# A change to a kernel

A Trainium2 kernel in raw Bass. Each change is traced through the code before it is run; then its result is given, and at the end why.

## The inputs

The reference program's inputs, by name, type and shape:

~~~text
x: float32 [16, 256, 512]
ctx_2048: float32 [16, 256, 512]
L0_attn_Wq: float32 [512, 512]
L0_attn_bq: float32 [512]
L0_attn_Wk: float32 [512, 512]
L0_attn_bk: float32 [512]
L0_attn_Wv: float32 [512, 512]
L0_attn_bv: float32 [512]
L0_attn_Wo: float32 [512, 512]
L0_attn_bo: float32 [512]
L0_attn_slopes: float32 [16]
L0_xattn_ssm_kernel: float32 [32, 512]
L0_xattn_D: float32 [32]
L0_ffn_router_gate: float32 [8, 512]
L0_ffn_expert_gate_up: float32 [8, 512, 512]
L0_ffn_expert_down: float32 [8, 256, 512]
~~~

## The kernel

This version passes the check below. Parts that the changes do not touch are left out, as marked.

~~~python
from contextlib import ExitStack
import concourse.bass as bass
from concourse import mybir
F32 = mybir.dt.float32
F32R = mybir.dt.float32r
BF16 = mybir.dt.bfloat16
I32 = mybir.dt.int32
U32 = mybir.dt.uint32
ALU = mybir.AluOpType
ACT = mybir.ActivationFunctionType
AX_X = mybir.AxisListType.X
P = 128
# ... lines 13 to 17 left out
def wait_apart(engine, semaphore, value, passed):
    engine.wait_ge(semaphore, value)
    engine.sem_inc(passed, 1)
# ... lines 21 to 33 left out
        last = pool.tensor_tensor(out, out, scratch, ALU.mult)
# ... lines 35 to 38 left out
def build_decoder(nc, x, ctx_t, wq_t, bq, wk_t, bk, wv_t, bv, wo_t, bo, slopes,
                  ssm_kernel, ssm_d, router_t, gate_up, down, out):
    B, T, E = x.shape
    H = slopes.shape[0]
    DH = E // H
    TT = T // P
    EC = E // P
    NT = B * TT
    HPC = P // DH
    Q_SCALE = DH ** -0.5
    SH = ssm_kernel.shape[0]
# ... lines 50 to 55 left out
    with ExitStack() as whole:
        def sem(name):
            return whole.enter_context(nc.semaphore(name))
        def sbuf(name, shape, dt=F32, scope=whole):
            return scope.enter_context(nc.sbuf_tensor(name, shape, dt))
        def psum(name, shape, scope):
            return scope.enter_context(nc.psum_tensor(name, shape, F32))
        passed = sem("passed")
# ... lines 64 to 84 left out
        kernel_pad = nc.dram_tensor("kernel_pad", [SH, P + E], F32)
# ... lines 86 to 93 left out
        with ExitStack() as scope:
            def sb(name, shape, dt=F32):
                return sbuf(name, shape, dt, scope)
            WEIGHT_BUFS = 2
            wq, wk, wv = [[sb(f"{name}_{part}", [P, EC, E], F32R) for part in ("hi", "lo")]
                          for name in ("wq", "wk", "wv")]
            xn_t = [sb(f"xn_t_{part}", [P, EC, T], F32R) for part in ("hi", "lo")]
            q_hi, q_lo, k_hi, k_lo = [sb(name, [P, EC, T], F32R) for name in ("q_hi", "q_lo", "k_hi", "k_lo")]
            x_in = [sb(f"x_in{i}", [P, TT, E]) for i in range(2)]
            xn = sb("xn", [P, TT, E])
            x1_stats_of = sb("x1_stats_of", [P, TT, 6])
            x1_moments_of = sb("x1_moments_of", [P, TT, 2])
            stats = sb("stats", [P, TT, 6])
            moments = sb("moments", [P, TT, 2])
            rstd = sb("rstd", [P, TT])
            x_mid = [sb(f"x_mid{i}", [P, TT, E]) for i in range(2)]
# ... lines 110 to 116 stand in the diff
            dist_neg = sb("dist_neg", [P, T + P])
            alibi = [sb(f"alibi{i}", [P, T + P]) for i in range(2)]
            kernel_row = sb("kernel_row", [SH, P + E])
            d_col = sb("d_col", [SH, 1])
            q_stack = sb("q_stack", [3 * DH, HPC, EC, T], F32R)
            k_stack = sb("k_stack", [3 * DH, HPC, EC, T], F32R)
            v = [sb(f"v{i}", [P, TT, E]) for i in range(2)]
# ... lines 124 to 136 left out
            o_norm = sb("o_norm", [P, HPC, T])
            o_t = [sb(f"o_t_{part}", [P, EC, T], F32R) for part in ("hi", "lo")]
# ... lines 139 to 148 left out
            small_load = sem("small_load")
            kernel_store = sem("kernel_store")
# ... lines 151 to 155 left out
            kernel_ready = sem("kernel_ready")
            stats_ready = sem("stats_ready")
            moments_ready = sem("moments_ready")
            rstd_ready = sem("rstd_ready")
            rstd_step = sem("rstd_step")
            xn_ready = sem("xn_ready")
            bias_added = sem("bias_added")
            xt_done = sem("xt_done")
            xt_kept = sem("xt_kept")
            q_done = sem("q_done")
            q_kept = sem("q_kept")
            k_done = sem("k_done")
            k_kept = sem("k_kept")
            v_done = sem("v_done")
            v_kept = sem("v_kept")
            inv_spread = sem("inv_spread")
            inv_kept = sem("inv_kept")
            inv_wide_ready = sem("inv_wide_ready")
            o_hi_kept = sem("o_hi_kept")
            o_lo_kept = sem("o_lo_kept")
            wo_done = sem("wo_done")
            x1_ready = sem("x1_ready")
            x1_stats = sem("x1_stats")
            x1_aggregated = sem("x1_aggregated")
            x1_moments = sem("x1_moments")
            x1_rstd_step = sem("x1_rstd_step")
            scores_ready = sem("scores_ready")
# ... lines 183 to 188 left out
            o_kept = sem("o_kept")
            def after(k, par):
                return (k, 1) if par == 0 else (k + 1, 0)
            def before(k, par):
                return (k, 0) if par == 1 else (k - 1, 1)
            def batch(k, par):
                return k * 2 + par
# ... lines 196 to 215 stand in the diff
                def load_x(k, par):
                    b = batch(k, par)
                    if not (isinstance(k, int) and k == 0):
                        sp.wait_ge(xn_ready, b * TT - TT)
                        sp.wait_ge(bias_added, b * TT - TT)
                    sp.dma_start(x_in[par][:], x_tiles[:, ds(b * TT, TT), :]).then_inc(x_load[par], 16)
                def store_x1(k, par):
                    b = batch(k, par)
                    sp.wait_ge(x1_ready, b * TT + TT)
                    sp.dma_start(x1_tiles[:, ds(b * TT, TT), :], x_mid[par][:]).then_inc(x1_stored[par], 16)
# ... lines 226 to 228 left out
                for src in (wq_t, wk_t, wv_t, wo_t):
                    for half in range(2):
                        if n >= WEIGHT_BUFS:
                            sp.wait_ge(w_ready, n + 1 - WEIGHT_BUFS)
                        if src is wo_t:
                            by_quad = src.rearrange("(c r d) f -> c d r f", c=EC, r=HPC)
                            for c in range(EC):
                                sp.dma_start(w_in[n % WEIGHT_BUFS][c * DH:c * DH + DH, :, :],
                                             by_quad[c][:, 2 * half:2 * half + 2, :]).then_inc(w_load[n % WEIGHT_BUFS], 16)
                        else:
                            sp.dma_start(w_in[n % WEIGHT_BUFS][:],
                                         src.rearrange("(h c p) f -> h p c f", h=2, p=P)[half])\
                                .then_inc(w_load[n % WEIGHT_BUFS], 16)
# ... lines 242 to 257 stand in the diff
                    sp.wait_ge(stack_load[r], B * STACK_LOADS)
                for par in range(2):
                    sp.wait_ge(x1_stored[par], GB // 2 * 16)
# ... lines 261 to 263 left out
                for par in range(2):
                    store_x1(B // 2 - 1, par)
                for par in range(2):
                    sp.wait_ge(x1_stored[par], B // 2 * 16)
                sp.wait_ge(kernel_store, 16)
            @block.gpsimd
            def _(pool):
# ... lines 271 to 275 left out
                pool.memset(kernel_row[:, 0:P], 0.0).then_inc(kernel_ready, 1)
# ... lines 277 to 279 left out
                def rstd_of(k, par):
                    wait_apart(pool, moments_ready, batch(k, par) * TT + TT, passed)
                    reciprocal_sqrt(pool, rstd[:], moments[:, :, 1], var_eps[:, 0:TT], newton[:, 0:TT], rstd_step,
# ... lines 283 to 313 stand in the diff
                    if not is_first(k, par):
                        wait_apart(pool, inv_spread, b * 2, passed)
                    for tt in range(TT):
# ... lines 317 to 332 stand in the diff
                reciprocal_sqrt(pool, all_rstd[:, 0:GT], all_moments[:, 0:GT, 1], var_eps[:, 0:GT], newton[:, 0:GT],
# ... lines 334 to 345 stand in the diff
                                last = pe.transpose(ps_proj[:, half, c * T + tt * P:c * T + tt * P + P],
# ... lines 347 to 356 stand in the diff
                    for e in range(EC):
                        for w_part, x_part in PARTS:
                            last = pe.matmul(ps_proj[:, half, c * T:c * T + T], w[w_part][:, e, f * P:f * P + P],
                                             xn_t[x_part][:, e, :], start=(e == 0 and w_part == x_part == 0),
                                             stop=(e == EC - 1 and w_part == 1))
                    if c == 1:
                        last.then_inc(done, 1)
                def token_rows(rows, w, tt, piece):
                    for e in (2 * piece, 2 * piece + 1):
                        for x_part, w_part in PARTS:
                            last = pe.matmul(ps_proj[:, tt, :], rows[x_part][:, e, tt * P:tt * P + P], w[w_part][:, e, :],
# ... lines 368 to 393 stand in the diff
                def scores(k, par, h):
                    b = batch(k, par)
                    r, c = h // EC, h % EC
                    if c == 0:
                        pe.wait_ge(stack_load[r], b * STACK_LOADS + STACK_LOADS)
                    if not is_first(k, par, h):
                        pe.wait_ge(max_ready, head(k, par, h) - 1)
# ... lines 401 to 403 left out
                    last.then_inc(scores_ready, 1)
                def probs_transposes(k, par, h):
                    pe.wait_ge(probs_ready, head(k, par, h) + 1)
# ... lines 407 to 413 left out
                def pv(k, par, r):
                    b = batch(k, par)
                    if r == 0:
                        pe.wait_ge(v_kept, b * TT + TT)
                    if r % 2 == 0 and not is_first(k, par):
                        pe.wait_ge(o_kept, b * 2 - 1 + r // 2)
                    for parity in range(2):
                        pe.wait_ge(probs_t_kept[parity], b * (H // 2) + (r + 1) * (HPC // 2))
                    for jt in range(TT):
                        for c in range(EC):
                            h = r * EC + c
                            features = slice(HEADS[h] * DH, HEADS[h] * DH + DH)
# ... lines 426 to 498 stand in the diff
                        f = 2 * half + c
                        dve.wait_ge(q_kept, n + (2 + c))
                        dve.scalar_tensor_tensor(q_lo[:, f, :], ps_proj[:, half, c * T:c * T + T], bq_col[:, f:f + 1],
                                                 q_hi[:, f, :], ALU.add, ALU.subtract).then_inc(q_kept, 1)
                def keep_k_lo(k, par, half):
                    n = batch(k, par) * (2 * EC) + half * 4
                    for c in range(2):
                        f = 2 * half + c
# ... lines 507 to 515 stand in the diff
                    dve.tensor_scalar(alibi[h % 2][:], dist_neg[:], slope_scaled[:, HEADS[h]:HEADS[h] + 1], None,
                                      ALU.mult).then_inc(alibi_ready, 1)
                def score_max(k, par, h):
                    g = head(k, par, h)
                    if not is_first(k, par, h):
                        dve.wait_ge(probs_ready, g - 1)
                    dve.wait_ge(alibi_ready, g + 1)
                    wait_apart(dve, scores_ready, g + 1, passed)
# ... lines 524 to 528 left out
                def keep_probs_t(k, par, h):
                    g = head(k, par, h)
                    dve.wait_ge(probs_t_ready, g + 1)
                    if not (is_first(k, par) and h < 2 * EC):
                        dve.wait_ge(pv_ready, quad(k, par, h // EC) - 1)
                    dve.tensor_copy(probs_t[h % (2 * HPC)][:], ps_probs_t[h % 2][:]).then_inc(probs_t_kept[h % 2], 1)
                def invert_sums(k, par):
                    b = batch(k, par)
                    dve.wait_ge(probs_ready, b * H + H)
                    dve.reciprocal(inv_sum[:], row_sum[par][:]).then_inc(inv_ready, 1)
                def normalise_o(k, par):
                    b = batch(k, par)
                    for half in range(2):
                        dve.wait_ge(pv_ready, b * HPC + 2 * half + 2)
                        dve.wait_ge(inv_kept, b * 2 + (half + 1))
# ... lines 544 to 576 stand in the diff
                            score_max(*nxt, 0)
                        if h + 2 < H:
# ... lines 579 to 611 stand in the diff
                def split_lo(n):
                    w, half = halves[n]
# ... lines 614 to 628 stand in the diff
                dve.wait_ge(alibi_step, 2)
                dve.tensor_tensor(dist_neg[:], dist_neg[:], dist[:], ALU.min).then_inc(alibi_step, 1)
                dve.tensor_scalar(slope_scaled[:], slope_row[:], 1 / Q_SCALE, None, ALU.mult).then_inc(alibi_step, 1)
                dve.tensor_tensor(kernel_row[:, P:P + 1], kernel_row[:, P:P + 1], d_col[:],
                                  ALU.add).then_inc(kernel_ready, 2)
                for half in range(2):
                    keep_q_lo(0, 0, half)
                split_lo(4)
# ... lines 637 to 644 stand in the diff
                head_alibi(0, 0, 0)
                head_alibi(0, 0, 1)
                score_max(0, 0, 0)
                dve.wait_ge(free_rows_store, 16)
                steps(dve, step)
                last = (B // 2 - 1, 1)
                if H - 1 in VECTOR_HEADS:
                    keep_probs_t(*last, H - 1)
                invert_sums(*last)
                normalise_o(*last)
# ... lines 655 to 670 stand in the diff
                        for r in range(HPC):
                            act.wait_ge(stack_load[r], batch(k, par) * STACK_LOADS)
                    if half:
                        act.wait_ge(q_kept, batch(k, par) * (2 * EC) + 4)
                    for c in range(2):
                        f = 2 * half + c
                        act.activation(q_hi[:, f, :], ps_proj[:, half, c * T:c * T + T], ACT.Identity,
                                       bias=bq_col[:, f:f + 1]).then_inc(q_kept, 1)
                def keep_k_hi(k, par, half):
                    act.wait_ge(k_done, batch(k, par) * 2 + (half + 1))
                    if half == 0 and not is_first(k, par):
                        for r in range(HPC):
                            act.wait_ge(stack_load[r], batch(k, par) * STACK_LOADS)
                    if half:
                        act.wait_ge(k_kept, batch(k, par) * (2 * EC) + 4)
                    for c in range(2):
                        f = 2 * half + c
                        act.activation(k_hi[:, f, :], ps_proj[:, half, c * T:c * T + T], ACT.Identity,
                                       bias=bk_col[:, f:f + 1]).then_inc(k_kept, 1)
                def exponentials(k, par, h):
# ... lines 691 to 694 left out
                    for tt in range(TT):
                        last = act.activation(probs[h % 2][:, tt, :], neg_scores[h % 2][:, tt, :], ACT.Exp,
                                              bias=neg_max[par][:, h, tt:tt + 1], scale=-1.0,
                                              accum_out=row_sum[par][:, tt, h:h + 1])
                    last.then_inc(probs_ready, 1)
                def keep_probs_t(k, par, h):
                    g = head(k, par, h)
                    act.wait_ge(probs_t_ready, g + 1)
                    if not (is_first(k, par) and h < 2 * EC):
                        act.wait_ge(pv_ready, quad(k, par, h // EC) - 1)
                    act.activation(probs_t[h % (2 * HPC)][:], ps_probs_t[h % 2][:], ACT.Copy).then_inc(probs_t_kept[h % 2], 1)
                def keep_inverses(k, par):
                    for half in range(2):
                        act.wait_ge(inv_spread, batch(k, par) * 2 + (half + 1))
# ... lines 709 to 719 stand in the diff
                            keep_probs_t(*prev, H - 1)
                        if h and h - 1 not in VECTOR_HEADS:
                            keep_probs_t(k, par, h - 1)
                        if h + 1 < H:
# ... lines 724 to 744 stand in the diff
                def split_hi(n):
                    w, half = halves[n]
                    act.wait_ge(w_load[n % WEIGHT_BUFS], n // WEIGHT_BUFS * 16 + (EC * 16 if w is wo else 16))
                    act.activation(w[0][:, 2 * half:2 * half + 2, :], w_in[n % WEIGHT_BUFS][:], ACT.Copy)\
# ... lines 749 to 764 stand in the diff
                act.wait_ge(w_ready, 8)
                act.wait_ge(free_rows_store, 16)
                act.wait_ge(alibi_step, 4)
                steps(act, step)
                if H - 1 not in VECTOR_HEADS:
                    keep_probs_t(B // 2 - 1, 1, H - 1)
                keep_inverses(B // 2 - 1, 1)
# ... lines 772 to 781 left out
            def sb(name, shape, dt=F32):
                return sbuf(name, shape, dt, scope)
# ... lines 784 to 861 left out
                def x_transposes(g, k, par):
                    n = k * 2 + (par + g * GB)
                    pe.wait_ge(c_xn, n * TT + TT)
                    pe.wait_ge(c_xt_kept, n + (1 - 2 + XT_START))
                    for c in range(EC):
                        for tt in range(TT):
                            last = pe.transpose(ps_y[par][:, c, tt * P:tt * P + P], xn_g[par][:, tt, c * P:c * P + P],
                                                ident[:])
                    last.then_inc(c_xt_done, 1)
# ... lines 871 to 920 left out
                def normalise(g, k, par):
                    n = k * 2 + (par + g * GB)
                    dve.wait_ge(c_xt_done, n + (1 - 2 + XT_DONE_START))
                    for tt in range(TT):
                        t = n * TT + tt
                        dve.tensor_scalar(xn_g[par][:, tt, :], row(x_res, t), all_moments[:, ds(t, 1), 0], all_rstd[:, ds(t, 1)],
                                          ALU.subtract, ALU.mult).then_inc(c_xn, 1)
# ... lines 928 to 987 left out
            def sb(name, shape, dt=F32):
                return sbuf(name, shape, dt, scope)
# ... lines 990 to 1539 left out
def kernel(x, ctx_2048, L0_attn_Wq, L0_attn_bq, L0_attn_Wk, L0_attn_bk, L0_attn_Wv, L0_attn_bv,
# ... lines 1541 to 1545 left out
    B, T, E = x.shape
# ... lines 1547 to 1570 left out
~~~

## The check

Each version is built for the chip and then run in the instruction-level simulator with its race detector on. The run must end, and the outputs must be finite and agree with the reference within bounds. A version can fail by a data race, a semaphore race, a deadlock, NaN or inf, wrong values, a read of memory that it has not written, or a refusal by the build. The simulator fills memory that was never written with NaN and refuses most reads of bytes that still belong to an earlier tile.

## Change 1, to the kernel above

~~~diff
--- before.py
+++ after.py
@@ -110,7 +110,7 @@
             wo = [sb(f"wo_{part}", [P, EC, E], F32R) for part in ("hi", "lo")]
             bq_col = sb("bq_col", [P, EC])
             bk_col = sb("bk_col", [P, EC])
-            bv_row = sb("bv_row", [P, E])
+            bv_col = sb("bv_col", [P, HPC])
             bo_row = sb("bo_row", [P, E])
             slope_row = sb("slope_row", [P, H])
             slope_scaled = sb("slope_scaled", [P, H])
@@ -196,20 +196,27 @@
             def head(k, par, h):
                 return k * (2 * H) + (par * H + h)
             HEADS = [c * HPC + r for r in range(HPC) for c in range(EC)]
-            INV_SLOT, NORM_SLOT = 1, 2
-            O_SLOTS, Q_SLOTS, K_SLOTS, V_SLOTS = (4, 5, 5, 6), (7, 8, 8, 9), (9, 10, 10, 11), (12, 13, 14, 15)
-            VECTOR_HEADS = (1, 5, 9, 13)
+            SPREAD_SLOT, NORM_SLOT, O_LO_SLOT = 1, 2, 4
+            Q_SLOTS, K_SLOTS, O_SLOTS, V_SLOTS = (3, 4, 5, 6), (7, 8, 9, 10), (11, 11, 12, 12), (13, 14, 14, 15)
+            X1_SLOTS = (13, 14)
+            BIAS_SLOT, STATS_SLOTS, RSTD_SLOT, XN_SLOTS = 1, (6, 7), 7, (11, 12)
+            VECTOR_HEADS = (2, 6, 15)
             STACK_LOADS = 6 * 16
+            SMALL_LOADS = 10
+            def after_next(k, par):
+                return k + 1, par
             def quad(k, par, r):
                 return batch(k, par) * HPC + r
             def is_first(k, par, h=0):
                 return isinstance(k, int) and k == 0 and par == 0 and h < 2
             def steps(eng, emit):
-                emit(0, 0, False, True)
-                with eng.Fori(0, B // 2 - 1) as k:
-                    emit(k, 1, True, True)
-                    emit(k + 1, 0, True, True)
-                emit(B // 2 - 1, 1, True, False)
+                emit(0, 0, False, True, True)
+                with eng.Fori(0, B // 2 - 2) as k:
+                    emit(k, 1, True, True, True)
+                    emit(k + 1, 0, True, True, True)
+                emit(B // 2 - 2, 1, True, True, True)
+                emit(B // 2 - 1, 0, True, True, False)
+                emit(B // 2 - 1, 1, True, False, False)
             block = scope.enter_context(nc.Block())
             @block.sync
             def _(sp):
@@ -242,16 +249,30 @@
                         n += 1
                 sp.wait_ge(free_row_step, 2)
                 sp.dma_start(row_table.rearrange("(p k) c -> p k c", p=P), free_rows[:]).then_inc(free_rows_store, 16)
-                load_x(1, 0)
-                load_x(1, 1)
-                sp.wait_ge(kernel_ready, 3)
-                sp.dma_start(kernel_pad[:, :], kernel_row[:]).then_inc(kernel_store, 16)
-                with sp.Fori(2, B // 2) as k:
-                    for par in range(2):
-                        store_x1(k - 2, par)
-                        load_x(k, par)
-                for par in range(2):
-                    store_x1(B // 2 - 2, par)
+                def stack(k, par, r, q_part):
+                    wait_apart(sp, q_kept if q_part else k_kept, batch(k, par) * (2 * EC) + 2 * EC, passed)
+                    if not is_first(k, par):
+                        wait_apart(sp, scores_ready, head(k, par, r * EC) + EC - H, passed)
+                    to, parts = (q_stack, (q_hi, q_lo, q_hi)) if q_part else (k_stack, (k_hi, k_hi, k_lo))
+                    for n, part in enumerate(parts):
+                        sp.dma_start(to[n * DH:n * DH + DH, r, :, :].bitcast(F32),
+                                     part[r * DH:r * DH + DH, :, :].bitcast(F32))\
+                            .then_inc(stack_load[r], 16)
+                STACK_ORDER = ((0, True), (1, True), (0, False), (1, False), (2, True), (2, False), (3, True), (3, False))
+                def step(k, par, has_before, has_after, has_after_next):
+                    if has_after_next:
+                        load_x(*after_next(k, par))
+                    if not has_before:
+                        sp.wait_ge(kernel_ready, 3)
+                        sp.dma_start(kernel_pad[:, :], kernel_row[:]).then_inc(kernel_store, 16)
+                    if has_after:
+                        for r, q_part in STACK_ORDER:
+                            stack(*after(k, par), r, q_part)
+                    if has_before and has_after:
+                        store_x1(*before(k, par))
+                for r, q_part in STACK_ORDER:
+                    stack(0, 0, r, q_part)
+                steps(sp, step)
                 sp.wait_ge(v_done, B * TT)
                 sp.wait_ge(bias_added, B * TT)
                 for r in range(HPC):
@@ -283,31 +304,16 @@
                                     batch(k, par) * RSTD_OPS, rstd_ready, passed)
                 def add_output_bias(k, par):
                     b = batch(k, par)
-                    pool.wait_ge(small_load, 16 * 7)
-                    wait_apart(pool, xn_ready, b * TT + TT, passed)
+                    pool.wait_ge(small_load, 16 * SMALL_LOADS)
+                    wait_apart(pool, x_load[par], k * 16 + 16, passed)
                     if not (isinstance(k, int) and k == 0):
                         wait_apart(pool, x1_stored[par], k * 16, passed)
                         wait_apart(pool, x1_stats, b * TT - TT, passed)
                     for tt in range(TT):
                         pool.tensor_tensor(x_mid[par][:, tt, :], x_in[par][:, tt, :], bo_row[:], ALU.add)\
                             .then_inc(bias_added, 1)
-                def stack(k, par, r, q_part):
-                    b = batch(k, par)
-                    wait_apart(pool, q_kept if q_part else k_kept, b * (2 * EC) + 2 * EC, passed)
-                    if not is_first(k, par):
-                        wait_apart(pool, scores_ready, head(k, par, r * EC) + EC - H, passed)
-                    to, parts = (q_stack, (q_hi, q_lo, q_hi)) if q_part else (k_stack, (k_hi, k_hi, k_lo))
-                    for n, part in enumerate(parts):
-                        pool.dma_start(to[n * DH:n * DH + DH, r, :, :], part[r * DH:r * DH + DH, :, :])\
-                            .then_inc(stack_load[r], 16)
-                STACK_ORDER = [(0, True), (1, True), (2, True), (0, False), (1, False), (2, False), (3, True), (3, False)]
-                STACK_SLOTS = (8, 9, 10, 11, 12, 13, 14, 15)
                 rstd_of(0, 0)
                 rstd_of(0, 1)
-                add_output_bias(0, 0)
-                for r in range(HPC):
-                    for q_part in (True, False):
-                        stack(0, 0, r, q_part)
                 def widen_inverses(k, par):
                     b = batch(k, par)
                     wait_apart(pool, inv_ready, b + 1, passed)
@@ -317,16 +323,14 @@
                         last = pool.tensor_copy(inv_wide[:, tt, :].rearrange("p (h d) -> p h d", d=DH),
                                                 inv_sum[:, tt, :].unsqueeze(2).to_broadcast([P, H, DH]))
                     last.then_inc(inv_wide_ready, 1)
-                def step(k, par, has_before, has_after):
+                def step(k, par, has_before, has_after, has_after_next):
                     for i in range(H):
                         if has_before and i == 0:
                             widen_inverses(*before(k, par))
-                        if has_before and has_after and i == 1:
-                            rstd_of(*after(k, par))
-                        if has_after and i == 7:
-                            add_output_bias(*after(k, par))
-                        if has_after and i in STACK_SLOTS:
-                            stack(*after(k, par), *STACK_ORDER[STACK_SLOTS.index(i)])
+                        if i == BIAS_SLOT:
+                            add_output_bias(k, par)
+                        if has_after_next and i == RSTD_SLOT:
+                            rstd_of(*after_next(k, par))
                 steps(pool, step)
                 widen_inverses(B // 2 - 1, 1)
                 pool.wait_ge(x1_moments, GB)
@@ -334,12 +338,12 @@
                                 x1_rstd_step, 0, x1_rstd, passed)
             @block.tensor
             def _(pe):
-                def x_transposes(k, par, bank_read, read):
+                def x_transposes(k, par):
                     b = batch(k, par)
                     pe.wait_ge(xn_ready, b * TT + TT)
                     for half in range(2):
-                        if bank_read is not None:
-                            pe.wait_ge(bank_read, read + half)
+                        if not is_first(k, par):
+                            pe.wait_ge(v_kept, b * TT - TT + half + 1)
                         for c in range(2):
                             for tt in range(TT):
                                 e = 2 * half + c
@@ -347,10 +351,12 @@
                                                     xn[:, tt, e * P:e * P + P], ident[:])
                         last.then_inc(xt_done, 1)
                 PARTS = ((0, 0), (0, 1), (1, 0))
-                def q_or_k(k, par, half, c, w, done):
+                def q_or_k(k, par, half, c, w, done, inverses_read):
                     b = batch(k, par)
                     if c == 0 and w is wq:
                         pe.wait_ge(xt_kept, b * 4 + 4)
+                        if inverses_read:
+                            pe.wait_ge(inv_kept, b * 2 - 4 + half + 1)
                     elif c == 0:
                         pe.wait_ge(q_kept, b * (2 * EC) + (4 * half + 4))
                     f = 2 * half + c
@@ -368,26 +374,32 @@
                                              start=(e == 0 and w_part == x_part == 0),
                                              stop=(e == EC - 1 and x_part == 1))
                     return last
-                def v_rows(k, par, tt, piece):
+                def v_rows(k, par, tt, piece, rows_added):
                     if piece == 0:
                         pe.wait_ge(k_kept, batch(k, par) * (2 * EC) + (4 * tt + 4))
+                        if rows_added:
+                            pe.wait_ge(x1_ready, batch(k, par) * TT - 2 * TT + tt + 1)
                     last = token_rows(xn_t, wv, tt, piece)
                     if piece == 1:
                         last.then_inc(v_done, 1)
-                def spread_inverses(k, par, v_read):
+                def spread_inverses(k, par, has_after_next):
                     pe.wait_ge(inv_wide_ready, batch(k, par) + 1)
                     for half in range(2):
-                        if v_read is not None:
-                            pe.wait_ge(v_kept, v_read + half)
+                        if has_after_next:
+                            pe.wait_ge(xt_kept, batch(k, par) * 4 + (2 * 4 + 2 * half + 2))
+                        else:
+                            pe.wait_ge(x1_ready, batch(k, par) * TT - TT + half + 1)
                         for c in range(2):
                             r = 2 * half + c
                             for tt in range(TT):
                                 last = pe.transpose(ps_proj[:, half, c * T + tt * P:c * T + tt * P + P],
                                                     inv_wide[:, tt, r * P:r * P + P], ident[:])
                         last.then_inc(inv_spread, 1)
-                def output_rows(k, par, tt, piece):
+                def output_rows(k, par, tt, piece, keys_after):
                     if piece == 0:
-                        pe.wait_ge(o_lo_kept, batch(k, par) * 2 + 2)
+                        pe.wait_ge(o_lo_kept, batch(k, par) * HPC + HPC)
+                        if keys_after:
+                            pe.wait_ge(k_kept, batch(k, par) * (2 * EC) + 4 * EC + (4 * tt + 4))
                     last = token_rows(o_t, wo, tt, piece)
                     if piece == 1:
                         last.then_inc(wo_done, 1)
@@ -426,73 +438,68 @@
                             last = pe.matmul(ps_o[c * DH:c * DH + DH, r, :], v[par][:, jt, features],
                                              probs_t[h % (2 * HPC)][:, jt, :], start=(jt == 0), stop=(jt == TT - 1))
                     last.then_inc(pv_ready, 1)
-                def step(k, par, has_before, has_after):
+                def step(k, par, has_before, has_after, has_after_next):
                     b, prev, nxt = batch(k, par), before(k, par), after(k, par)
                     for h in range(H):
                         if h + 2 < H:
                             scores(k, par, h + 2)
                         elif has_after:
                             scores(*nxt, h + 2 - H)
-                        if has_before and h == INV_SLOT:
-                            spread_inverses(*prev, b * TT + 1)
-                        for n, slot in enumerate(O_SLOTS):
-                            if has_before and h == slot:
-                                output_rows(*prev, n // 2, n % 2)
-                        if has_after and h == O_SLOTS[-1]:
-                            if has_before:
-                                x_transposes(*nxt, x1_ready, b * TT - TT + 1)
-                            else:
-                                x_transposes(*nxt, v_kept, 1)
-                        if has_after:
-                            for n in range(4):
-                                if h == Q_SLOTS[n]:
-                                    q_or_k(*nxt, n // 2, n % 2, wq, q_done)
-                                if h == K_SLOTS[n]:
-                                    q_or_k(*nxt, n // 2, n % 2, wk, k_done)
-                                if h == V_SLOTS[n]:
-                                    v_rows(*nxt, n // 2, n % 2)
+                        if has_after and h == 0:
+                            x_transposes(*nxt)
+                        if has_before and h == SPREAD_SLOT:
+                            spread_inverses(*prev, has_after)
+                        for n in range(4):
+                            if has_after and h == Q_SLOTS[n]:
+                                q_or_k(*nxt, n // 2, n % 2, wq, q_done, has_before)
+                            if has_after and h == K_SLOTS[n]:
+                                q_or_k(*nxt, n // 2, n % 2, wk, k_done, False)
+                            if has_before and h == O_SLOTS[n]:
+                                output_rows(*prev, n // 2, n % 2, has_after)
+                            if has_after and h == V_SLOTS[n]:
+                                v_rows(*nxt, n // 2, n % 2, has_before)
                         probs_transposes(k, par, h)
                         if h and h % EC == 0:
                             pv(k, par, h // EC - 1)
                         elif h == 0 and has_before:
                             pv(*prev, HPC - 1)
                 pe.wait_ge(consts, 2)
-                x_transposes(0, 0, None, 0)
+                x_transposes(0, 0)
                 for w, done, halves in ((wq, q_done, 2), (wk, k_done, 4)):
                     pe.wait_ge(w_ready, halves)
                     for n in range(4):
-                        q_or_k(0, 0, n // 2, n % 2, w, done)
+                        q_or_k(0, 0, n // 2, n % 2, w, done, False)
                 pe.wait_ge(w_ready, 6)
                 for n in range(4):
-                    v_rows(0, 0, n // 2, n % 2)
+                    v_rows(0, 0, n // 2, n % 2, False)
                 pe.wait_ge(w_ready, 8)
                 scores(0, 0, 0)
                 scores(0, 0, 1)
                 steps(pe, step)
                 pv(B // 2 - 1, 1, HPC - 1)
-                spread_inverses(B // 2 - 1, 1, None)
+                spread_inverses(B // 2 - 1, 1, False)
                 for n in range(4):
-                    output_rows(B // 2 - 1, 1, n // 2, n % 2)
+                    output_rows(B // 2 - 1, 1, n // 2, n % 2, False)
             @block.vector
             def _(dve):
-                def token_stats(k, par):
+                def token_stats(k, par, tt):
                     dve.wait_ge(x_load[par], k * 16 + 16)
-                    for tt in range(TT):
-                        dve.bn_stats(stats[:, tt, :], x_in[par][:, tt, :]).then_inc(stats_ready, 1)
-                def token_moments(k, par):
+                    dve.bn_stats(stats[:, tt, :], x_in[par][:, tt, :]).then_inc(stats_ready, 1)
+                    if tt == 0:
+                        return
                     wait_apart(dve, stats_ready, batch(k, par) * TT + TT, passed)
-                    for tt in range(TT):
-                        dve.bn_aggr(moments[:, tt, :], stats[:, tt, :]).then_inc(moments_ready, 1)
+                    for t in range(TT):
+                        dve.bn_aggr(moments[:, t, :], stats[:, t, :]).then_inc(moments_ready, 1)
                 def normalise(k, par, tt):
                     dve.wait_ge(rstd_ready, batch(k, par) + 1)
                     dve.tensor_scalar(xn[:, tt, :], x_in[par][:, tt, :], moments[:, tt, 0:1], rstd[:, tt:tt + 1],
                                       ALU.subtract, ALU.mult).then_inc(xn_ready, 1)
-                def keep_t_lo(k, par, to, kept):
+                def keep_t_lo(k, par):
                     for half in range(2):
-                        dve.wait_ge(kept, batch(k, par) * 4 + (2 * half + 1))
-                        dve.tensor_tensor(to[1][:, 2 * half:2 * half + 2, :],
+                        dve.wait_ge(xt_kept, batch(k, par) * 4 + (2 * half + 1))
+                        dve.tensor_tensor(xn_t[1][:, 2 * half:2 * half + 2, :],
                                           ps_proj[:, half, :].rearrange("p (c t) -> p c t", t=T),
-                                          to[0][:, 2 * half:2 * half + 2, :], ALU.subtract).then_inc(kept, 1)
+                                          xn_t[0][:, 2 * half:2 * half + 2, :], ALU.subtract).then_inc(xt_kept, 1)
                 def keep_q_lo(k, par, half):
                     n = batch(k, par) * (2 * EC) + half * 4
                     for c in range(2):
@@ -507,9 +514,6 @@
                         dve.wait_ge(k_kept, n + (2 + c))
                         dve.scalar_tensor_tensor(k_lo[:, f, :], ps_proj[:, half, c * T:c * T + T], bk_col[:, f:f + 1],
                                                  k_hi[:, f, :], ALU.add, ALU.subtract).then_inc(k_kept, 1)
-                def keep_v(k, par, tt):
-                    dve.wait_ge(v_done, batch(k, par) * TT + (tt + 1))
-                    dve.tensor_tensor(v[par][:, tt, :], ps_proj[:, tt, :], bv_row[:], ALU.add).then_inc(v_kept, 1)
                 def head_alibi(k, par, h):
                     if not is_first(k, par, h):
                         dve.wait_ge(max_ready, head(k, par, h) - 1)
@@ -544,33 +548,30 @@
                         dve.tensor_tensor(o_norm[:, 2 * half:2 * half + 2, :], ps_o[:, 2 * half:2 * half + 2, :],
                                           inv_b[:, 2 * half:2 * half + 2, :], ALU.mult).then_inc(o_kept, 1)
                 def keep_o_lo(k, par):
-                    for half in range(2):
-                        dve.wait_ge(o_hi_kept, batch(k, par) * 2 + (half + 1))
-                        dve.tensor_tensor(o_t[1][:, 2 * half:2 * half + 2, :], o_norm[:, 2 * half:2 * half + 2, :],
-                                          o_t[0][:, 2 * half:2 * half + 2, :], ALU.subtract).then_inc(o_lo_kept, 1)
+                    for r in range(HPC):
+                        dve.wait_ge(o_hi_kept, batch(k, par) * HPC + (r + 1))
+                        dve.scalar_tensor_tensor(o_t[1][:, r, :], o_norm[:, r, :], bv_col[:, r:r + 1], o_t[0][:, r, :],
+                                                 ALU.add, ALU.subtract).then_inc(o_lo_kept, 1)
                 def add_attention(k, par, tt):
                     b = batch(k, par)
                     dve.wait_ge(wo_done, b * TT + (tt + 1))
                     dve.wait_ge(bias_added, b * TT + TT)
                     dve.tensor_tensor(x_mid[par][:, tt, :], ps_proj[:, tt, :], x_mid[par][:, tt, :],
                                       ALU.add).then_inc(x1_ready, 1)
-                def x1_statistics(k, par):
+                def x1_statistics(k, par, tt):
                     b = batch(k, par)
-                    dve.wait_ge(x1_ready, b * TT + TT)
-                    for tt in range(TT):
-                        dve.bn_stats(x1_stats_of[:, tt, :], x_mid[par][:, tt, :]).then_inc(x1_stats, 1)
+                    dve.wait_ge(x1_ready, b * TT + (tt + 1))
+                    dve.bn_stats(x1_stats_of[:, tt, :], x_mid[par][:, tt, :]).then_inc(x1_stats, 1)
+                    if tt == 0:
+                        return
                     wait_apart(dve, x1_stats, b * TT + TT, passed)
-                    for tt in range(TT):
-                        dve.bn_aggr(x1_moments_of[:, tt, :], x1_stats_of[:, tt, :]).then_inc(x1_aggregated, 1)
+                    for t in range(TT):
+                        dve.bn_aggr(x1_moments_of[:, t, :], x1_stats_of[:, t, :]).then_inc(x1_aggregated, 1)
                     dve.wait_ge(x1_aggregated, b * TT + TT)
                     dve.tensor_copy(all_moments[:, ds(b * TT, TT), :], x1_moments_of[:]).then_inc(x1_moments, 1)
-                def step(k, par, has_before, has_after):
+                def step(k, par, has_before, has_after, has_after_next):
                     prev, nxt = before(k, par), after(k, par)
                     for h in range(H):
-                        if h == 0 and has_before and H - 1 in VECTOR_HEADS:
-                            keep_probs_t(*prev, H - 1)
-                        if h and h - 1 in VECTOR_HEADS:
-                            keep_probs_t(k, par, h - 1)
                         if h + 1 < H:
                             score_max(k, par, h + 1)
                         elif has_after:
@@ -579,33 +580,33 @@
                             head_alibi(k, par, h + 2)
                         elif has_after:
                             head_alibi(*nxt, h + 2 - H)
+                        if h == 0 and has_before and H - 1 in VECTOR_HEADS:
+                            keep_probs_t(*prev, H - 1)
+                        if h and h - 1 in VECTOR_HEADS:
+                            keep_probs_t(k, par, h - 1)
                         if has_before and h == 0:
                             invert_sums(*prev)
                         if has_before and h == NORM_SLOT:
                             normalise_o(*prev)
-                        if has_before and h == NORM_SLOT + 1:
+                        if has_before and h == O_LO_SLOT:
                             keep_o_lo(*prev)
-                        if has_before and h in (O_SLOTS[1], O_SLOTS[3]):
-                            add_attention(*prev, O_SLOTS.index(h) // 2)
-                        if has_before and h == O_SLOTS[3] + 1:
-                            x1_statistics(*prev)
-                        if has_after:
-                            if h == 0 and has_before:
-                                token_stats(*nxt)
-                                token_moments(*nxt)
-                            if h in (2, 3):
-                                normalise(*nxt, h - 2)
-                            if h == O_SLOTS[-1]:
-                                keep_t_lo(*nxt, xn_t, xt_kept)
-                            for half in range(2):
-                                if h == Q_SLOTS[2 * half + 1]:
-                                    keep_q_lo(*nxt, half)
-                                if h == K_SLOTS[2 * half + 1]:
-                                    keep_k_lo(*nxt, half)
-                                if h == V_SLOTS[2 * half + 1]:
-                                    keep_v(*nxt, half)
-                token_stats(0, 0)
-                token_moments(0, 0)
+                        if has_after and h == 1:
+                            keep_t_lo(*nxt)
+                        for half in range(2):
+                            if has_before and h == X1_SLOTS[half]:
+                                add_attention(*prev, half)
+                            if has_after and h == Q_SLOTS[2 * half + 1] + 1:
+                                keep_q_lo(*nxt, half)
+                            if has_after and h == K_SLOTS[2 * half + 1] + 1:
+                                keep_k_lo(*nxt, half)
+                            if has_before and h == X1_SLOTS[half]:
+                                x1_statistics(*prev, half)
+                            if has_after_next and h == STATS_SLOTS[half]:
+                                token_stats(*after_next(k, par), half)
+                            if has_after_next and h == XN_SLOTS[half]:
+                                normalise(*after_next(k, par), half)
+                for tt in range(TT):
+                    token_stats(0, 0, tt)
                 for tt in range(TT):
                     normalise(0, 0, tt)
                 halves = [(w, half) for w in (wq, wk, wv, wo) for half in range(2)]
@@ -614,15 +615,17 @@
                     dve.wait_ge(w_hi_ready, n + 1)
                     dve.tensor_tensor(w[1][:, 2 * half:2 * half + 2, :], w_in[n % WEIGHT_BUFS][:],
                                       w[0][:, 2 * half:2 * half + 2, :], ALU.subtract).then_inc(w_ready, 1)
-                token_stats(0, 1)
-                token_moments(0, 1)
+                for tt in range(TT):
+                    token_stats(0, 1, tt)
                 split_lo(0)
                 split_lo(1)
-                keep_t_lo(0, 0, xn_t, xt_kept)
+                keep_t_lo(0, 0)
+                for tt in range(TT):
+                    normalise(0, 1, tt)
                 split_lo(2)
                 split_lo(3)
                 dve.wait_ge(consts, 3)
-                dve.wait_ge(small_load, 16 * 7)
+                dve.wait_ge(small_load, 16 * SMALL_LOADS)
                 dve.tensor_copy(dist[:], dist_i[:]).then_inc(alibi_step, 1)
                 dve.wait_ge(alibi_step, 1)
                 dve.tensor_scalar(dist_neg[:], dist[:], -1.0, None, ALU.mult).then_inc(alibi_step, 1)
@@ -637,8 +640,6 @@
                 split_lo(5)
                 for half in range(2):
                     keep_k_lo(0, 0, half)
-                for tt in range(TT):
-                    keep_v(0, 0, tt)
                 split_lo(6)
                 split_lo(7)
                 dve.wait_ge(alibi_step, 4)
@@ -655,16 +656,19 @@
                 keep_o_lo(*last)
                 for tt in range(TT):
                     add_attention(*last, tt)
-                x1_statistics(*last)
+                    x1_statistics(*last, tt)
             @block.scalar
             def _(act):
-                def keep_t_hi(k, par, to, done, kept):
+                def keep_t_hi(k, par):
                     for half in range(2):
-                        act.wait_ge(done, batch(k, par) * 2 + (half + 1))
+                        act.wait_ge(xt_done, batch(k, par) * 2 + (half + 1))
                         if half:
-                            act.wait_ge(kept, batch(k, par) * 4 + 2)
-                        act.activation(to[0][:, 2 * half:2 * half + 2, :], ps_proj[:, half, :], ACT.Copy)\
-                            .then_inc(kept, 1)
+                            act.wait_ge(xt_kept, batch(k, par) * 4 + 2)
+                        act.activation(xn_t[0][:, 2 * half:2 * half + 2, :], ps_proj[:, half, :], ACT.Copy)\
+                            .then_inc(xt_kept, 1)
+                def keep_v(k, par, tt):
+                    act.wait_ge(v_done, batch(k, par) * TT + (tt + 1))
+                    act.activation(v[par][:, tt, :], ps_proj[:, tt, :], ACT.Copy).then_inc(v_kept, 1)
                 def keep_q_hi(k, par, half):
                     act.wait_ge(q_done, batch(k, par) * 2 + (half + 1))
                     if half == 0 and not is_first(k, par):
@@ -709,11 +713,11 @@
                         act.activation(inv_b[:, 2 * half:2 * half + 2, :], ps_proj[:, half, :], ACT.Copy)\
                             .then_inc(inv_kept, 1)
                 def keep_o_hi(k, par):
-                    for half in range(2):
-                        act.wait_ge(o_kept, batch(k, par) * 2 + (half + 1))
-                        act.activation(o_t[0][:, 2 * half:2 * half + 2, :], o_norm[:, 2 * half:2 * half + 2, :], ACT.Copy)\
+                    for r in range(HPC):
+                        act.wait_ge(o_kept, batch(k, par) * 2 + (r // 2 + 1))
+                        act.activation(o_t[0][:, r, :], o_norm[:, r, :], ACT.Identity, bias=bv_col[:, r:r + 1])\
                             .then_inc(o_hi_kept, 1)
-                def step(k, par, has_before, has_after):
+                def step(k, par, has_before, has_after, has_after_next):
                     prev, nxt = before(k, par), after(k, par)
                     for h in range(H):
                         if h == 0 and has_before and H - 1 not in VECTOR_HEADS:
@@ -724,21 +728,27 @@
                             exponentials(k, par, h + 1)
                         elif has_after:
                             exponentials(*nxt, 0)
-                        if has_before and h == INV_SLOT:
+                        if has_before and h == SPREAD_SLOT:
                             keep_inverses(*prev)
                         if has_before and h == NORM_SLOT:
                             keep_o_hi(*prev)
-                        if has_after and h == O_SLOTS[-1]:
-                            keep_t_hi(*nxt, xn_t, xt_done, xt_kept)
+                        if has_after and h == 0:
+                            keep_t_hi(*nxt)
                         for half in range(2):
+                            if has_after and h == V_SLOTS[2 * half + 1]:
+                                keep_v(*nxt, half)
                             if has_after and h == Q_SLOTS[2 * half + 1]:
                                 keep_q_hi(*nxt, half)
                             if has_after and h == K_SLOTS[2 * half + 1]:
                                 keep_k_hi(*nxt, half)
                 for dst, src in ((bq_col, bq), (bk_col, bk)):
                     act.dma_start(dst[:], src).then_inc(small_load, 16)
-                for dst, src in ((bv_row, bv), (bo_row, bo), (slope_row, slopes)):
+                for dst, src in ((bo_row, bo), (slope_row, slopes)):
                     act.dma_start(dst[:], src.partition_broadcast(P)).then_inc(small_load, 16)
+                by_quad = bv.rearrange("(c r d) -> c d r", c=EC, r=HPC)
+                for c in range(EC):
+                    act.dma_start(bv_col[c * DH:c * DH + DH, :], by_quad[c], allow_slow_non_contiguous=True)\
+                        .then_inc(small_load, 16)
                 act.dma_start(d_col[:], ssm_d.rearrange("(h o) -> h o", o=1)).then_inc(small_load, 16)
                 act.dma_start(kernel_row[:, P:], ssm_kernel).then_inc(small_load, 16)
                 halves = [(w, half) for w in (wq, wk, wv, wo) for half in range(2)]
@@ -749,16 +759,18 @@
                         .then_inc(w_hi_ready, 1)
                 split_hi(0)
                 split_hi(1)
-                keep_t_hi(0, 0, xn_t, xt_done, xt_kept)
+                keep_t_hi(0, 0)
                 split_hi(2)
                 split_hi(3)
-                act.wait_ge(small_load, 16 * 7)
+                act.wait_ge(small_load, 16 * SMALL_LOADS)
                 for half in range(2):
                     keep_q_hi(0, 0, half)
                 split_hi(4)
                 split_hi(5)
                 for half in range(2):
                     keep_k_hi(0, 0, half)
+                for tt in range(TT):
+                    keep_v(0, 0, tt)
                 split_hi(6)
                 split_hi(7)
                 exponentials(0, 0, 0)
~~~

### Trace

1. The hunks in order.
   - `bv_row` becomes `bv_col` [P, HPC].
   - New slot tables. `steps` peels two trailing batches and adds `has_after_next`.
   - `sync` takes over `stack`, `load_x` and `store_x1` (`stack_load`, `x1_stored`, `x_load`).
   - `gpsimd` loses the stacks, and `add_output_bias` moves to slot 1.
   - `tensor` changes the waits and slots on the two `ps_proj` banks.
   - `vector` splits the statistics by `tt`, moves `xn` a batch ahead, and drops `keep_v`.
   - `scalar` gains `keep_v`, biases `keep_o_hi` and loads `bv_col`.

2. Small loads. `SMALL_LOADS = 10`. The increments are bq, bk (2), bo, slopes (2), four `bv_col` pieces, d_col and kernel_row: 2+2+4+1+1 = 10, and all waits ask for 16 * 10. The four pieces cover partitions c*DH to c*DH+DH for c in 0..3, so with DH = 32 all 128 are written. `keep_o_hi` and `keep_o_lo` read them after both engines' `small_load` waits. The bias is added after normalisation, where the probabilities sum to one, so the value agrees. Closed.

3. Batch numbering. Call a step by its batch n. `emit(0,0)` is n=0; the loop k in 0..B/2-3 gives n=1,2,...; then come n=B-3, B-2 and B-1. The last two have `has_after_next` False; n=B-1 also has `has_after` False. Loads in step n fetch n+2 up to B-1. Stores in step n cover n-1 for n=1..B-2, so batches 0..B-3; the tail stores B-2 and B-1. Counts match.

4. Can SP block? In step n, `load_x(n+2)` waits `xn_ready` and `bias_added` at (n+2)*2-2 = 2n+2, so batches 0..n. Batch n's `add_output_bias` runs at pool slot 1 of step n and needs `x1_stored` of n-2, which SP stored in step n-1. The stacks of n+1 need q and k kept during step n, and the store of n-1 needs `x1_ready` from vector slots 13 and 14. No cycle.

5. `xn` and its moments. `normalise(n+2)` runs at h=11, 12 of step n and overwrites `xn` read by `x_transposes(n+1)` at h=0 of that step. Its order comes through `keep_t_lo` at h=1: for each half it waits on ACT's `xt_kept`, which waits that half's `xt_done`. Prologue: `normalise(0,1)` stands after `keep_t_lo(0,0)`. The statistics of n+2 overwrite `moments` at h=7, after `normalise(n+1)` in step n-1, and the pool reads them after `moments_ready`. Closed by those waits.

6. `ps_proj` in a middle step, say n=4: nxt=5, prev=3.
   - h=0: `x_transposes(5)` waits `v_kept` 5*2-2+half+1 = 9, 10, so batch 4's V was read.
   - h=1: spread of 3 waits `xt_kept` 12+8+2*half+2 = 22, 24, so both parts of batch 5's half were kept.
   - h=3: q waits `inv_kept` 5*2-4+half+1 = 7, 8, batch 3's inverses.
   - h=7: k waits `q_kept`.
   - h=11: output rows of 3 wait `k_kept` 24+16+4*tt+4 = 44, 48, batch 5's.
   - h=13: v of 5 waits `x1_ready` 10-4+tt+1 = 7, 8, batch 3's rows.
   The chain is whole, and each consumer sits at or after its producer's slot, so there is no cycle here either.

7. The first step has no prev: transposes, q without `inv_kept`, k, then v with `rows_added` False. V overwrites a bank only after `k_kept`. Closed.

8. The last step, n=B-1: `has_after` False, so no `x_transposes` stand at h=0. `spread_inverses(*prev, has_after)` takes the else branch with batch(prev) = B-2: `pe.wait_ge(x1_ready, batch(k, par) * TT - TT + half + 1)`, that is (B-3)*2+half+1, the attention add of batch B-3. But the previous users of both banks are `v_rows` of batch B-1, issued in step B-2 at slots 13..15, and ACT's `keep_v(B-1, half)` reading them. The same `x1_ready` values were already waited by those `v_rows`, so this wait adds nothing. The removed code waited `v_kept` at `b * TT + 1` + half here. Does anything else order ACT's read before the overwrite?

9. ACT order around it. In step B-2, h=14: `exponentials(15)`, then `keep_v(0)`. At h=15: keep of probs 14, `exponentials(B-1, 0)`, then `keep_v(1)`. In step B-1, h=0: `exponentials(1)`; 15 is in VECTOR_HEADS, so ACT keeps no probs there.
   PE order from its last V piece at h=15 to the spread: `probs_transposes(15)`, `pv(B-2, 2)` belongs earlier, then in step B-1 `scores(2)`, `probs_transposes(0)`, `pv(B-2, 3)`, `scores(3)`, spread.
   - `probs_transposes(0)` waits `probs_ready` for head 0 of B-1. That exponential follows `keep_v(0)` but precedes `keep_v(1)`. Bank 0 is thereby covered; bank 1 is not.
   - `scores(3)` waits `max_ready` at base+2, the maxima of heads 0 and 1. `score_max(1)` needs `probs_ready` only up to the preceding batch's end.
   - `pv(B-2, 3)` waits `probs_t_kept`: head 14 from ACT before `keep_v(1)`, head 15 from the vector engine. Its `v_kept` wait is only for r == 0.
   - `inv_wide_ready` comes from the pool after `invert_sums(B-2)`, which needs exponentials of B-2 only.
   The first `v_kept` wait for B-1 is `pv(B-1, 0)` at h=4, after the spread. The unprinted lines of `probs_transposes` and `exponentials` would have to add a wait on something after `keep_v(1)`; no printed line does so.

10. So PE's transposes into `ps_proj[:, 1, ...]` and ACT's `keep_v(B-1, 1)` read of `ps_proj[:, 1, :]` have no order. The Trainium skill's PSUM page says that two engines on one bank and quadrant collide and that nothing in the hardware arbitrates, and that ordering must be by semaphore. The epilogue's spread, with batch B-1, waits `x1_ready` of B-2, which is the right last reader; only the last `step` call is open.

11. Remaining: `v[par]` reuse. `keep_v(n+1)` overwrites the buffer read by `pv(n-1, 3)` at h=0 of step n; PE issues V later and `v_done` carries that order. `o_t` is ordered by `o_lo_kept` at HPC per batch and `wo_done` of the previous batch, reached through `x1_ready`. No other fault shows.

12. Weighing: no count mismatch or cycle appeared. The missing order in step 8 exists on every schedule, even if timing usually lets ACT finish first, and a detector working from semaphores reports it. A data race on PSUM bank half 1 in the last batch is the forecast.

Verdict before the run: it fails with a data race (chance of passing: 8 in 100).

### Result

The version failed with a data race.

~~~text
PsumBankConflict: PSUM bank conflict (core 0): PE WRITE(ps_proj) and the earlier Activation READ(ps_proj) both use PSUM bank 7, partitions 0-31, and nothing orders them: the earlier instruction is Activation instruction #971 and engine PE is only synchronized with Activation instructions through #970.
Prior Instruction I-5774 : ACT Activation wait:S[v_done]>=32 out=[dt.float32@v1_set+512:[[1024, 128], [1, 512]]] in=[dt.float32@ps_proj_set+512:[[1024, 128], [1, 512]], 0, 1, 0] func=ActivationFunctionType.Copy  update:S[v_kept]++1
Current Instruction I-3188 :  PE Matmult wait:S[x1_ready]>=28 out=[dt.float32@ps_proj_set+512:[[1024, 128], [1, 128]]] in=[dt.float32@ident_set:[[128, 128], [1, 128]], dt.float32@inv_wide_set+256:[[1024, 128], [1, 128]]] start_tensor_calc=True stop_tensor_calc=True is_transpose=True tile_size=(128, 128) tile_position=(0, 0) 
~~~

## Trying a fix

Steps 8 to 10 found it. Activation #971, waiting `v_done` 32, is `keep_v` of batch 15, half 1, so B is 16. The PE spread waits only `x1_ready` 28, that is (16-3)*2+2. A repair can make the last step's spread wait for `v_kept` of batch 15.

~~~diff
--- before.py
+++ after.py
@@ -449,4 +449,6 @@
                             x_transposes(*nxt)
                         if has_before and h == SPREAD_SLOT:
+                            if not has_after:
+                                pe.wait_ge(v_kept, b * TT + TT)
                             spread_inverses(*prev, has_after)
                         for n in range(4):
~~~

In the last step b is 15, so PE waits for `v_kept` 32, the total that ACT's two copies per batch reach; both banks are then read. ACT issues the last copy in the preceding step, and that copy needs only V rows that PE issued before the spread, so no cycle appears. Other `spread_inverses` calls keep fitting waits. The remaining risk is a fault hidden until now in the new schedule or the left-out lines. Chance of passing: 85 in 100.

The patched version passed the check.

The run confirms the order at the last step's spread; the patched version was not run on a chip. The patch cures the fault. It waits 32 before both halves, so it gives up the overlap of half 0's transposes with the copy of half 1. The forecast's "needs only V rows" is false: in ACT's order `exponentials(*nxt, 0)` stands before that copy. It still needs nothing that PE issues after the spread, so no cycle follows.

## Why change 1 failed

The rule is in the message and on the Trainium skill's PSUM page: accesses by two engines to one bank and quadrant must be ordered by semaphore. In the last step the starting kernel waited `v_kept` from `b * TT + 1`, that is 31 and 32, which protected both halves.

On a chip. The fault is exposed there too: the page says colliding accesses raise `PSUM_COLLISION` and corrupt reads whenever they overlap. No chip run was made.

The trace in hindsight. The forecast was right. Steps 8 and 9 decided it: step 8 found that the `else` wait names an old reader, and step 9 found that half 0 was covered through `probs_ready` while half 1 was not. Step 1 is wrong on a point that does not bear on the forecast: `load_x` and `store_x1` already stood in the `sync` block, and only `stack` moved there from `gpsimd`. Step 1 also speaks of two peeled trailing batches, where three calls stand after the loop, as step 3 lists; that does not bear on the forecast either. Step 9 left the unprinted lines of `probs_transposes` and `exponentials` open; the result settles that they add no wait covering `keep_v(1)`. Step 12's remark that no count mismatch or cycle appeared is supported by the patched version, which adds only this wait and passes.

To carry over. When a PSUM bank's users are re-ordered and a wait is picked by a flag, work out for each peeled first and last step which instruction really used the bank last, and check that this wait, or an order already carried by other waits, puts that access before the overwrite for every half.
